# A change to a kernel

A Trainium2 kernel in raw Bass. Each change is traced through the code before it is run; then its result is given, and at the end why.

## The inputs

From the reference program:

~~~python
kernel_name = 'mk_xattn_ffn_d1_seqx_r8_d1c038'
~~~

The reference program's inputs, by name, type and shape:

~~~text
x: float32 [8, 256, 256]
ctx_2048: float32 [8, 1601, 256]
itok_BxS_0_1023: int32 [8, 256]
L0_xattn_W_kvc: float32 [256, 64]
L0_xattn_W_dq: float32 [256, 96]
L0_xattn_W_uq: float32 [96, 2048]
L0_xattn_W_qr: float32 [96, 1024]
L0_xattn_W_uk: float32 [64, 2048]
L0_xattn_W_kr: float32 [64, 64]
L0_xattn_W_uv: float32 [64, 2048]
L0_xattn_W_o: float32 [2048, 256]
L0_ffn_gate_w: float32 [256, 8]
L0_ffn_gate_b: float32 [8]
L0_ffn_expert_w: float32 [8, 256, 256]
L0_ffn_expert_b: float32 [8, 256]
~~~

## The kernel

This version passes the check below. Parts that the changes do not touch are left out, as marked.

~~~python
from contextlib import ExitStack
import numpy as np
import concourse.bass as bass
from concourse import mybir
F32 = mybir.dt.float32
F32R = mybir.dt.float32r
BF16 = mybir.dt.bfloat16
I32 = mybir.dt.int32
ALU = mybir.AluOpType
ACT = mybir.ActivationFunctionType
AX = mybir.AxisListType
P = 128
B, L, D = 8, 256, 256
LK = 1601
H, HD = 16, 128
KVC, QC, R = 64, 96, 64
LOOKBACK = 8
NE, O = 8, 256
# ... lines 19 to 21 left out
DC = D // P
TPB = L // P
TILES = B * TPB
HG = 4
GPT = H // HG
GROUPS = TILES * GPT
SLOTS = TPB * GPT
# ... lines 29 to 34 stand in the diff
        def sb(name, shape, dt=F32):
# ... lines 36 to 41 stand in the diff
        qc_all = sb("qc_all", [QC, B * L])
        wq_hi, wq_lo = sb("wq_hi", [QC, H, P], F32R), sb("wq_lo", [QC, H, P], F32R)
        wo_hi, wo_lo = sb("wo_hi", [P, PAIRS, D], F32R), sb("wo_lo", [P, PAIRS, D], F32R)
        we_hi, we_lo = sb("we_hi", [P, DC, NE * O], F32R), sb("we_lo", [P, DC, NE * O], F32R)
# ... lines 46 to 48 left out
        bias3 = sb("bias3", [3, NE * O], BF16)
        ones3 = sb("ones3", [3, P], BF16)
        ident = sb("ident", [P, P])
# ... lines 52 to 56 left out
        kcat = sb("kcat", [P, B, P])
        kT_all = sb("kT_all", [P, B, P])
        seg_i = sb("seg_i", [P, TILES], I32)
# ... lines 60 to 65 stand in the diff
        def S(name):
            if name not in block_sems:
                block_sems[name] = sem(name)
            return block_sems[name]
# ... lines 70 to 78 stand in the diff
        eq2, eq_cum, eq_in, gt2 = sb("eq2", [P, NE]), sb("eq_cum", [P, NE]), sb("eq_in", [P, NE]), sb("gt2", [P, NE])
        gates = [sb(f"gates{i}", [P, NE]) for i in range(2)]
        eout = [sb(f"eout{i}", [P, 2, O]) for i in range(2)]
        acc = [sb(f"acc{i}", [P, D]) for i in range(2)]
        prep_only = ExitStack()
        def tmp(name, shape, dt=F32):
            return prep_only.enter_context(nc.sbuf_tensor(name, shape, dt))
# ... lines 86 to 93 left out
        eb_r = tmp("eb_r", [16, 2, P])
        in_lo, in_both = tmp("in_lo", [P, TILES]), tmp("in_both", [P, TILES])
        row_ok = tmp("row_ok", [P, 1])
# ... lines 97 to 102 stand in the diff
        mv_all = tmp("mv_all", [P, TILES, 2])
        veps_all = tmp("veps_all", [P, TILES])
        rstd_all = tmp("rstd_all", [P, TILES])
# ... lines 106 to 111 left out
        X_PARTS = [slice(0, TPB), slice(TPB, 6), slice(6, 11), slice(11, TILES)]
# ... lines 113 to 123 left out
        def _(sp):
            def load_x(i):
                ts = X_PARTS[i]
# ... lines 127 to 132 left out
            sp.dma_start(gate_bias[:], gate_b.partition_broadcast(P)).then_inc(S("ld_gate_bias"), 16)
            sp.dma_start(ropeq[:], rope[0:L, :].rearrange("(t p) (a n) -> p t a n", p=P, a=2)).then_inc(S("ld_ropeq"), 16)
            sp.dma_start(wuvT[:], w_uv_t.rearrange("(h p) n -> p h n", p=P)).then_inc(S("ld_wuv"), 16)
            sp.dma_start(wo_raw[:, 0:H // 2, :], w_o[0:H // 2 * HD, :].rearrange("(h p) n -> p h n", p=P)).then_inc(S("ld_wo0"), 16)
            load_x(2)
# ... lines 138 to 143 stand in the diff
            act.dma_start(wkr[:], w_kr).then_inc(S("ld_kv"), 16)
# ... lines 145 to 165 left out
        def _(pool):
# ... lines 167 to 170 left out
            pool.affine_select(out=ident[:], in_=ident[:], compare_op=ALU.not_equal, fill=1.0, base=0,
                               pattern=[[-1, P]], channel_multiplier=1).then_inc(S("ident_done"), 1)
# ... lines 173 to 180 left out
            pool.tensor_tensor(rstd_all[:, 0:TPB], veps_all[:, 0:TPB], half_neg[:, 0:TPB], ALU.pow).then_inc(S("rstd_done"), 1)
            pool.dma_start(eb[:], expert_b.rearrange("e (a n) -> (e a) n", n=P)).then_inc(S("ld_eb_wg"), 16)
# ... lines 183 to 188 stand in the diff
            norm_stats(dve, X_PARTS[0])
            add_eps(dve, X_PARTS[0])
            dve.wait_ge(S("rstd_done"), 1)
            for t in range(TPB):
                dve.tensor_scalar(xn[0][:, t, :], x_all[:, t, :], mv_all[:, t, 0:1], rstd_all[:, t:t + 1],
                                  ALU.subtract, ALU.mult).then_inc(S("xn_done"), 1)
# ... lines 195 to 209 left out
            for i in range(2):
                dve.wait_ge(S("k_mm"), i + 1)
                bs = slice(4 * i, 4 * i + 4)
                rows = bank[i].rearrange("p (b n) -> p b n", b=4)
# ... lines 214 to 289 left out
        def gb(name, shape, dt=F32):
            return general_mem.enter_context(nc.sbuf_tensor(name, shape, dt))
# ... lines 292 to 299 left out
        q_l, q_h, qT_h = gb("q_l", [P, H, P]), gb("q_h", [P, P]), gb("qT_h", [P, P])
# ... lines 301 to 306 stand in the diff
        rope_a = [sb(f"rope_a{i}", [P, HG, R]) for i in range(2)]
# ... lines 308 to 315 left out
        oT_hi = [sb(f"oT_hi{i}", [P, 2, P], F32R) for i in range(2)]
# ... lines 317 to 322 stand in the diff
        general_names = [
            "g_const", "g_rope_ld", "g_ctx_ld", "g_kvT_mm", "g_kvT_sb", "g_rows_mm", "g_rows_nope", "g_rows_parts",
            "g_rows_sb", "g_kT_mm", "g_kT_sb", "g_mask", "g_qc", "g_q_mm", "g_q_parts", "g_q_sb", "g_qh", "g_qhT_mm", "g_qhT_sb",
# ... lines 326 to 339 stand in the diff
        def live(i, end):
            return not isinstance(i, int) or 0 <= i < end
        fold_bank = [B_E, B_Y]
# ... lines 343 to 364 left out
        def late_rstd(pool, i):
            ts = X_PARTS[i]
# ... lines 367 to 386 left out
        def x_columns(act, n):
# ... lines 388 to 391 left out
        def latent(pe, n):
# ... lines 393 to 403 left out
        def we_high(act, n):
            c, cols = expert_piece(n)
# ... lines 406 to 408 left out
        def we_low(pool, n):
            c, cols = expert_piece(n)
            pool.wait_ge(m["we_hi_done"], n + 1)
            pool.tensor_tensor(we_lo[:, c, cols], we_raw[:, c, cols], we_hi[:, c, cols].bitcast(F32), ALU.subtract
                               ).then_inc(m["we_lo_done"], 1)
        FOLDS, EXPERT_PIECES = PAIRS // 2, DC * NE // 2
# ... lines 415 to 422 stand in the diff
            with eng.Fori(2, B - 1) as b:
                for k in range(SLOTS):
# ... lines 425 to 427 left out
        def mm3(pe, out_ap, l_hi, l_lo, r_hi, r_lo, start=True, stop=True):
            pe.matmul(out_ap, l_hi, r_hi, start=start, stop=False)
            pe.matmul(out_ap, l_hi, r_lo, start=False, stop=False)
            return pe.matmul(out_ap, l_lo, r_hi, start=False, stop=stop)
# ... lines 432 to 467 left out
        def general_pe(pe):
# ... lines 469 to 476 left out
            def batch(b):
# ... lines 478 to 483 left out
                for k, _ in CHUNKS:
                    at = KVC * (k % 8)
# ... lines 486 to 495 left out
            def tile(b, j, t):
# ... lines 497 to 525 left out
                for q in range(PAIRS):
                    mm = mm3(pe, B_Y[:, 0:D], oT_hi_l[:, q, :], oT_lo_l[:, q, :], wo_hi[:, q, :], wo_lo[:, q, :],
                             start=(q == 0), stop=(q == PAIRS - 1))
# ... lines 529 to 535 stand in the diff
                    mm = gate_product(pe, c, 0)
                mm.then_inc(m["g_gate_mm"], 1)
                for kc in range(GPT):
                    cols = slice(512 * kc, 512 * kc + 512)
# ... lines 540 to 546 left out
        def general_act(act):
# ... lines 548 to 560 left out
            def tile(b, j, t):
# ... lines 562 to 578 left out
                for e in range(NE):
                    act.wait_ge(m["g_acc"], NE * t + e)
                    act.activation(eout[0][:, 0, :], bank[e // 2][:, O * (e % 2):O * (e % 2) + O], ACT.Relu,
                                   scale=gates[0][:, e:e + 1]).then_inc(m["g_relu"], 1)
# ... lines 583 to 597 left out
        def general_dve(dve, carry_wait, top_two):
# ... lines 599 to 636 left out
            def tile(b, j, t):
# ... lines 638 to 659 left out
                with dve.Fori(0, H) as h:
# ... lines 661 to 674 left out
                    dve.tensor_scalar(sc_l[:, 0:LK], sc_l[:, 0:LK], rec_l[:], None, ALU.mult).then_inc(m["g_prob"], 1)
                    dve.wait_ge(m["g_pv_mm"], n)
                    dve.tensor_copy(o_l[:, bass.ds(KVC * h, KVC)], bank[0][:, 0:KVC]).then_inc(m["g_o_sb"], 1)
                for n in range(2):
                    dve.wait_ge(m["g_oT_hi"], 2 * (t + 1))
# ... lines 680 to 696 stand in the diff
                dve.wait_ge(m["g_gate_mm"], t + 1)
                top_two("g_topk", t)
                dve.tensor_scalar(gates[0][:], gt2[:], 0.5, None, ALU.mult).then_inc(m["g_gates"], 1)
                for e in range(NE):
                    dve.wait_ge(m["g_relu"], NE * t + e + 1)
                    if e == 0:
# ... lines 703 to 709 stand in the diff
        def _(pe):
            def slot(b, k):
                i, g, t = SLOTS * b + k, k % GPT, TPB * b + k // GPT
# ... lines 713 to 759 left out
                if live(i + 1, GROUPS):
# ... lines 761 to 765 left out
                    mm.then_inc(m["qT_done"], 1)
                if g == 3 and live(t - 1, TILES):
                    at_least(pe, "x2n_done", t)
# ... lines 769 to 776 stand in the diff
                    fold_o(pe, 3)
                if piece_of(i - 1, B - 1):
                    at_least(pe, "nope_copied", i + 2)
# ... lines 780 to 795 stand in the diff
                                 start=False, stop=(c == DC - 1))
                    mm.then_inc(m["e_done"], 1)
                if live(i - 1, GROUPS):
# ... lines 799 to 808 left out
                    for odd in range(2):
                        mm = pe.matmul(B_O[KVC * odd:KVC * odd + KVC, 0:D], v_cur[:], pT[q1][:, odd::2, :],
# ... lines 811 to 818 stand in the diff
        def _(act):
            def slot(b, k):
                i, g, t = SLOTS * b + k, k % GPT, TPB * b + k // GPT
# ... lines 822 to 833 left out
                if live(i - 1, GROUPS):
                    at_least(act, "pT_done", i)
                    at_least(act, "pv_done", i - 2)
                    act.copy(pT[1 - r][:], B_PT[:, :].rearrange("p (h n) -> p h n", h=HG)).then_inc(m["pT_sb"], 1)
                if live(i + 1, GROUPS):
                    at_least(act, "qT_done", i + 2)
                    at_least(act, "s_done", i)
                    act.copy(qT[1 - r][:], B_QT[:, :].rearrange("p (h n) -> p h n", h=HG)).then_inc(m["qT_sb"], 1)
# ... lines 842 to 848 stand in the diff
                    at_least(act, "pT_done", i - 1)
# ... lines 850 to 854 left out
                if live(i - 1, GROUPS):
                    at_least(act, "pv_done", i)
                    at_least(act, "y_done", i - 2)
                    act.copy(oT_hi[1 - r][:], B_O[:, 0:D].rearrange("p (q n) -> p q n", q=2)).then_inc(m["oT_hi_done"], 1)
                if piece_of(i, B - 1):
                    x_columns(act, i + 1)
# ... lines 861 to 880 stand in the diff
        def _(pool):
            def slot(b, k):
# ... lines 883 to 893 left out
                def second_norm():
                    if g == 2 and live(t - 1, TILES):
                        at_least(pool, "ln_step", 3 * t)
                        at_least(pool, "x2n_done", t - 1)
                        pool.tensor_tensor(rstd2[:], veps2[:], half_neg[:, 0:1], ALU.pow).then_inc(m["rstd2_done"], 1)
                draining = isinstance(i, int) and i >= GROUPS
# ... lines 900 to 918 stand in the diff
                    at_least(pool, "mask_step", 4 * tq + 1)
                    pool.sem_inc(m["waits_passed"], 1)
                    pool.tensor_scalar(m_after[:], kidx[:], seg_t[:, 0:1], NEG, ALU.is_gt, ALU.mult).then_inc(m["mask_step"], 1)
                if g == 2 and live(tq, TILES):
                    at_least(pool, "mask_step", 4 * tq + 1)
                    pool.sem_inc(m["waits_passed"], 1)
                    pool.tensor_scalar(m_before[:], kidx[:], seg_t[:, 1:2], NEG, ALU.is_lt, ALU.mult).then_inc(m["mask_step"], 1)
                if g == 3 and live(tq, TILES):
                    at_least(pool, "mask_step", 4 * tq + 3)
                    at_least(pool, "score_max", i - 3)
                    pool.tensor_tensor(mask[(k // GPT + 1) % 2][:], m_before[:], m_after[:], ALU.add).then_inc(m["mask_step"], 1)
                if live(i, GROUPS):
                    at_least(pool, "recip_done", i + 1)
                    p = prob[r]
# ... lines 933 to 940 stand in the diff
        def _(dve):
            dve.wait_ge(S("ld_ropeq"), 16)
            dve.wait_ge(S("ld_gate_bias"), 16)
            def carry_wait():
                dve.sem_inc(m["waits_passed"], 1)
            def top_two(step_sem, tile, steps=range(7)):
                n = 6 * tile
                for step in steps:
# ... lines 949 to 957 left out
                    elif step == 2:
                        dve.tensor_scalar(need[:], top8[:, 0:1], top8[:, 1:2], 1.0, ALU.is_equal, ALU.add)
                        dve.tensor_scalar(gt2[:], logit[:], top8[:, 1:2], None, ALU.is_gt)
                        dve.tensor_scalar(eq2[:], logit[:], top8[:, 1:2], None, ALU.is_equal).then_inc(m[step_sem], 1)
                    elif step == 3:
                        dve.tensor_tensor_scan(eq_cum[:], ones8[:], eq2[:], 0.0, ALU.mult, ALU.add).then_inc(m[step_sem], 1)
                    elif step == 4:
                        dve.scalar_tensor_tensor(out=eq_in[:], in0=eq_cum[:], scalar=need[:], in1=eq2[:],
# ... lines 966 to 971 stand in the diff
                bv = b + (k - 1) // SLOTS
                if live(i - 2, GROUPS):
# ... lines 974 to 1002 left out
                if isinstance(i, int) and i in (-1, 0):
# ... lines 1004 to 1014 stand in the diff
                if g == 0 and live(t - 2, TILES):
# ... lines 1016 to 1026 stand in the diff
                    top_two("gate_step", t - 2, [2])
                if g == 1 and live(t - 1, TILES):
                    dve.wait_ge(m["ln_step"], 3 * t - 2)
                    at_least(dve, "x2n_done", t - 1)
                    carry_wait()
# ... lines 1032 to 1046 left out
                    dve.tensor_scalar(veps2[:], mv2[:, 1:2], EPS, None, ALU.add).then_inc(m["ln_step"], 1)
# ... lines 1048 to 1053 left out
                if isinstance(i, int) and i in (-2, -1):
                    late_stats(dve, i + 4)
# ... lines 1056 to 1073 stand in the diff
        def _(sp):
            for r in range(3):
# ... lines 1076 to 1088 stand in the diff
        "gate_w", "gate_b", "expert_w", "expert_b", "rope", "w_kvc_t"]
def rope_table():
    half = R // 2
# ... lines 1092 to 1116 left out
~~~

## The check

Each version is built for the chip and then run in the instruction-level simulator with its race detector on. The run must end, and the outputs must be finite and agree with the reference within bounds. A version can fail by a data race, a semaphore race, a deadlock, NaN or inf, wrong values, a read of memory that it has not written, or a refusal by the build. The simulator fills memory that was never written with NaN and refuses most reads of bytes that still belong to an earlier tile.

## Change 1, to the kernel above

~~~diff
--- before.py
+++ after.py
@@ -29,6 +29,11 @@
 PAIRS = H // 2
 KCH = -(-LK // P)
 BIG = 3e38
+NS = 14
+CAP = NS * P
+ROW = D + 2
+NJ = TPB * NS + NE - 1
+NOWHERE = 8192.0
 def kernel_program(nc, x, ctx_t, itok, w_kvc, w_dq, w_uq_t, w_qr, w_uk_t, w_kr, w_uv_t, w_o,
                    gate_w, gate_b, expert_w, expert_b, rope, w_kvc_t, out):
     with ExitStack() as ctx:
@@ -36,6 +41,8 @@
             return ctx.enter_context(nc.sbuf_tensor(name, shape, dt))
         def sem(name):
             return ctx.enter_context(nc.semaphore(name))
+        slots = nc.dram_tensor("slots", (NE * CAP, ROW), F32)
+        halves = nc.dram_tensor("halves", (2 * NS * P, D), F32)
         psum = ctx.enter_context(nc.psum_tensor("psum", [P, 8 * 512], F32))
         bank = [psum[:, 512 * i:512 * i + 512] for i in range(8)]
         x_all = sb("x_all", [P, TILES, D])
@@ -60,6 +67,11 @@
         seg = sb("seg", [P, TILES, 2])
         half_neg = sb("half_neg", [P, TILES])
         ones8 = sb("ones8", [P, NE])
+        before16, ones16 = sb("before16", [P, P], BF16), sb("ones16", [P, P], BF16)
+        token = sb("token", [P, TILES])
+        region, filled = sb("region", [P, NE]), sb("filled", [P, NE])
+        job_no, block_at = sb("job_no", [P, NJ]), sb("block_at", [P, NS])
+        pad_row = sb("pad_row", [P, ROW])
         flag = sb("flag", [1, 1], I32)
         v_cur = sb("v_cur", [P, KVC])
         block_sems = {}
@@ -70,9 +82,12 @@
         qc_hi = [sb(f"qc_hi{i}", [QC, P], F32R) for i in range(2)]
         qc_lo = [sb(f"qc_lo{i}", [QC, P], F32R) for i in range(2)]
         seg_t = sb("seg_t", [P, 2])
-        x2 = [sb(f"x2_{i}", [P, D]) for i in range(2)]
         st2, mv2, veps2, rstd2 = sb("st2", [P, 6]), sb("mv2", [P, 2]), sb("veps2", [P, 1]), sb("rstd2", [P, 1])
-        x2n = sb("x2n", [P, D])
+        row = [sb(f"row{i}", [P, ROW]) for i in range(2)]
+        chosen16 = sb("chosen16", [P, NE], BF16)
+        place, taken = sb("place", [P, NE]), sb("taken", [P, NE])
+        place_hi, place_sum = sb("place_hi", [P, 1]), sb("place_sum", [P, 1])
+        place_i = [sb(f"place_i{i}", [P, 2], I32) for i in range(2)]
         xT_hi = [sb(f"xT_hi{i}", [P, DC, P], F32R) for i in range(2)]
         xT_lo = [sb(f"xT_lo{i}", [P, DC, P], F32R) for i in range(2)]
         logit, top8, need = sb("logit", [P, NE]), sb("top8", [P, NE]), sb("need", [P, 1])
@@ -97,6 +112,8 @@
         ones_col = tmp("ones_col", [P, 1])
         table_probe = tmp("table_probe", [P, 1])
         kidx_i = tmp("kidx_i", [P, P], I32)
+        token_i, region_i = tmp("token_i", [P, TILES], I32), tmp("region_i", [P, NE], I32)
+        job_no_i, block_at_i = tmp("job_no_i", [P, NJ], I32), tmp("block_at_i", [P, NS], I32)
         tmp("ring_room", [P, 26 * P])
         wdq = tmp("wdq", [P, DC, QC])
         st_all = tmp("st_all", [P, TILES, 6])
@@ -138,6 +155,9 @@
             load_x(3)
             sp.dma_start(wo_raw[:, H // 2:H, :], w_o[H // 2 * HD:H * HD, :].rearrange("(h p) n -> p h n", p=P)).then_inc(S("ld_wo1"), 16)
             sp.dma_start(we_raw[:], expert_w.rearrange("(c p) n -> p c n", p=P)).then_inc(S("ld_we"), 16)
+            sp.wait_ge(S("pad_set"), 2)
+            for e in range(NE):
+                sp.dma_start(slots.ap()[CAP * e:CAP * e + P, :], pad_row[:]).then_inc(S("padded"), 16)
         @prep.scalar
         def _(act):
             act.dma_start(wkvcT[:], w_kvc_t).then_inc(S("ld_kv"), 16)
@@ -183,6 +203,22 @@
             pool.wait_ge(S("veps_done"), 2)
             ts = X_PARTS[1]
             pool.tensor_tensor(rstd_all[:, ts], veps_all[:, ts], half_neg[:, ts], ALU.pow).then_inc(S("rstd_done"), 1)
+            pool.memset(pad_row[:, 0:D], 0.0).then_inc(S("pad_set"), 1)
+            pool.memset(pad_row[:, D:ROW], NOWHERE).then_inc(S("pad_set"), 1)
+            pool.memset(ones16[:], 1.0).then_inc(S("ones16_set"), 1)
+            pool.wait_ge(S("ones16_set"), 1)
+            pool.affine_select(out=before16[:], in_=ones16[:], compare_op=ALU.is_gt, fill=0.0, base=0,
+                               pattern=[[1, P]], channel_multiplier=-1).then_inc(S("before16_done"), 1)
+            pool.iota(token_i[:], [[P, TILES]], base=0, channel_multiplier=1).then_inc(S("counts_up"), 1)
+            pool.iota(region_i[:], [[CAP, NE]], base=0, channel_multiplier=0).then_inc(S("counts_up"), 1)
+            pool.iota(job_no_i[:], [[1, NJ]], base=0, channel_multiplier=0).then_inc(S("counts_up"), 1)
+            pool.iota(block_at_i[:], [[P, NS]], base=0, channel_multiplier=0).then_inc(S("counts_up"), 1)
+            pool.wait_ge(S("counts_up"), 4)
+            pool.tensor_copy(token[:], token_i[:]).then_inc(S("counted"), 1)
+            pool.tensor_copy(region[:], region_i[:]).then_inc(S("counted"), 1)
+            pool.tensor_copy(filled[:], region_i[:]).then_inc(S("counted"), 1)
+            pool.tensor_copy(job_no[:], job_no_i[:]).then_inc(S("counted"), 1)
+            pool.tensor_copy(block_at[:], block_at_i[:]).then_inc(S("counted"), 1)
         @prep.vector
         def _(dve):
             dve.wait_ge(S("ld_x0"), 16)
@@ -301,6 +337,7 @@
         ra_l, rb_l = gb("ra_l", [P, 8, R]), gb("rb_l", [P, 8, R])
         mx_l, sum_l, rec_l = gb("mx_l", [P, 1]), gb("sum_l", [P, 1]), gb("rec_l", [P, 1])
         o_l = gb("o_l", [P, H * KVC])
+        x2_g = gb("x2_g", [P, D])
         oT_hi_l, oT_lo_l = gb("oT_hi_l", [P, PAIRS, P], F32R), gb("oT_lo_l", [P, PAIRS, P], F32R)
         general_mem.close()
         q_sb = [sb(f"q_sb{i}", [P, HG, P]) for i in range(2)]
@@ -317,6 +354,20 @@
         oT_lo = [sb(f"oT_lo{i}", [P, 2, P], F32R) for i in range(2)]
         m_after, m_before = sb("m_after", [P, P]), sb("m_before", [P, P])
         mask = [sb(f"mask{i}", [P, P]) for i in range(2)]
+        wanted = [sb(f"wanted{i}", [P, ROW]) for i in range(4)]
+        jx_hi = [sb(f"jx_hi{i}", [P, DC, P], F32R) for i in range(2)]
+        jx_lo = [sb(f"jx_lo{i}", [P, DC, P], F32R) for i in range(2)]
+        jout = [sb(f"jout{i}", [P, D]) for i in range(4)]
+        jidx = [sb(f"jidx{i}", [P, 1], I32) for i in range(4)]
+        is_high = [sb(f"is_high{i}", [P, 1]) for i in range(4)]
+        counts, blocks, blocks_to = sb("counts", [P, NE]), sb("blocks", [P, NE]), sb("blocks_to", [P, NE])
+        begun = sb("begun", [P, NE, NS])
+        skip_rows, last_row, row_step = sb("skip_rows", [P, NE]), sb("last_row", [P, NE]), sb("row_step", [P, NE])
+        passed, weighed = sb("passed", [P, NJ, NE - 1]), sb("weighed", [P, NJ, NE - 1])
+        job_expert, job_skip, job_last = sb("job_expert", [P, NJ]), sb("job_skip", [P, NJ]), sb("job_last", [P, NJ])
+        job_region = sb("job_region", [P, NJ])
+        job_row, job_cols = sb("job_row", [P, NJ], I32), sb("job_cols", [P, NJ], I32)
+        half = [sb(f"half{i}", [P, NS, D]) for i in range(2)]
         B_Q, B_E, B_QT, B_PT, _, _, B_Y, B_X = bank
         B_S = [bank[4 + i].rearrange("p (h n) -> p h n", h=HG) for i in range(2)]
         B_O = B_X
@@ -326,14 +377,21 @@
             "g_s_mm", "g_masked", "g_max", "g_shifted", "g_exp", "g_rec", "g_prob", "g_pT_mm", "g_pT_sb", "g_pv_mm",
             "g_o_sb", "g_oT_mm", "g_oT_hi", "g_oT_lo", "g_y_mm", "g_ln", "g_rstd", "g_x2n", "g_xT_mm", "g_xT_hi", "g_xT_lo",
             "g_gate_mm", "g_topk", "g_gates", "g_e_mm", "g_relu", "g_acc", "g_stored", "g_carried"]
-        names = general_names + ["q_done", "qT_done", "s_done", "pT_done", "pv_done", "y_done", "xT_done", "gate_done", "e_done",
+        names = ["q_done", "qT_done", "s_done", "pT_done", "pv_done", "y_done", "xT_done", "gate_done", "e_done",
                  "nope_copied", "qT_sb", "exp_done", "pT_sb", "oT_hi_done", "xT_hi_done", "relu_done",
                  "rope_parts", "score_max", "recip_done", "oT_lo_done", "x2_done",
                  "ln_step", "x2n_done", "xT_lo_done", "gates_ready", "gate_step", "logit_part", "qc_split", "mask_step",
                  "v_ready", "x_normed", "x_turned", "x_columns", "latent_mm", "latent_sb", "wo_hi_done",
                  "wo_lo_done", "fold_o_mm", "we_hi_done", "we_lo_done", "qc_hi_done", "waits_passed",
-                 "rope_joined", "prob_normed", "rstd2_done", "acc_step", "out_stored0", "out_stored1"]
+                 "rope_joined", "prob_normed", "rstd2_done", "acc_step", "out_stored0", "out_stored1",
+                 "chosen", "rank_done", "place_step", "placed", "token_set", "sent0", "sent1", "table_step", "table_done",
+                 "ld_job0", "ld_job1", "ld_job2", "ld_job3", "jT_done", "jx_hi_done", "jx_lo_done", "jidx_done", "is_high_done",
+                 "je_done", "jrelu_done", "put0", "put1", "put2", "put3", "half_added", "sum_stored",
+                 *(f"ld_half{i}" for i in range(8))]
         m = {n: sem(n) for n in names}
+        shared = ("latent", "fold", "wo_", "we_", "x_", "waits", "logit", "out_stored", "sent", "ld_", "put", "sum_stored")
+        near_only = [n for n in names if not n.startswith(shared)]
+        m.update({n: m[near] for n, near in zip(general_names, near_only)})
         def at_least(eng, name, n):
             if not isinstance(n, int) or n > 0:
                 eng.wait_ge(m[name], n)
@@ -415,8 +473,15 @@
         def piece_of(i, count):
             return isinstance(i, int) and 0 <= i < count
         main = ctx.enter_context(nc.Block())
-        def expert_bank(f):
-            return B_Q if isinstance(f, int) and f > GROUPS - 8 and f % 2 else B_E
+        EXPERT_BANKS = [B_E, B_Q]
+        JOB_TURNED = [B_QT, B_PT]
+        SUM_PARTS = [slice(4 * n, min(4 * n + 4, NS)) for n in range(4)]
+        def gathered(tile):
+            return not isinstance(tile, int) or tile < NS
+        def dense_group(f):
+            return isinstance(f, int) and GPT * NS <= f < GROUPS
+        def x2_of(tile):
+            return x_all[:, bass.ds(tile, 1), :].rearrange("p a d -> p (a d)")
         def walk(eng, slot):
             for k in range(-3, 2 * SLOTS):
                 slot(k // SLOTS if k > 0 else 0, k % SLOTS if k > 0 else k)
@@ -529,7 +594,7 @@
                 mm.then_inc(m["g_y_mm"], 1)
                 pe.wait_ge(m["g_x2n"], t + 1)
                 for c in range(DC):
-                    mm = pe.transpose(B_X[:, P * c:P * c + P], x2n[:, P * c:P * c + P], ident[:])
+                    mm = pe.transpose(B_X[:, P * c:P * c + P], row[0][:, P * c:P * c + P], ident[:])
                 mm.then_inc(m["g_xT_mm"], 1)
                 pe.wait_ge(m["g_xT_lo"], t + 1)
                 for c in range(DC):
@@ -680,17 +745,17 @@
                     dve.tensor_tensor(oT_lo_l[:, 4 * n:4 * n + 4, :], bank[4 + n][:, :].rearrange("p (q n) -> p q n", q=4),
                                       oT_hi_l[:, 4 * n:4 * n + 4, :].bitcast(F32), ALU.subtract).then_inc(m["g_oT_lo"], 1)
                 dve.wait_ge(m["g_y_mm"], t + 1)
-                dve.tensor_tensor(x2[0][:], B_Y[:, 0:D], x_all[:, bass.ds(t, 1), :].rearrange("p a d -> p (a d)"),
+                dve.tensor_tensor(x2_g[:], B_Y[:, 0:D], x_all[:, bass.ds(t, 1), :].rearrange("p a d -> p (a d)"),
                                   ALU.add).then_inc(m["g_ln"], 1)
                 dve.wait_ge(m["g_ln"], 4 * t + 1)
-                dve.bn_stats(st2[:], x2[0][:]).then_inc(m["g_ln"], 1)
+                dve.bn_stats(st2[:], x2_g[:]).then_inc(m["g_ln"], 1)
                 dve.wait_ge(m["g_ln"], 4 * t + 2)
                 carry_wait()
                 dve.bn_aggr(mv2[:], st2[:]).then_inc(m["g_ln"], 1)
                 dve.wait_ge(m["g_ln"], 4 * t + 3)
                 dve.tensor_scalar(veps2[:], mv2[:, 1:2], EPS, None, ALU.add).then_inc(m["g_ln"], 1)
                 dve.wait_ge(m["g_rstd"], t + 1)
-                dve.tensor_scalar(x2n[:], x2[0][:], mv2[:, 0:1], rstd2[:], ALU.subtract, ALU.mult).then_inc(m["g_x2n"], 1)
+                dve.tensor_scalar(row[0][:, 0:D], x2_g[:], mv2[:, 0:1], rstd2[:], ALU.subtract, ALU.mult).then_inc(m["g_x2n"], 1)
                 dve.wait_ge(m["g_xT_hi"], t + 1)
                 dve.tensor_tensor(xT_lo[0][:], B_X[:, 0:D].rearrange("p (c n) -> p c n", c=DC), xT_hi[0][:].bitcast(F32),
                                   ALU.subtract).then_inc(m["g_xT_lo"], 1)
@@ -703,7 +768,7 @@
                         dve.wait_ge(m["g_stored"], 16 * t)
                     else:
                         dve.wait_ge(m["g_acc"], NE * t + e)
-                    dve.tensor_tensor(acc[0][:], x2[0][:] if e == 0 else acc[0][:], eout[0][:, 0, :], ALU.add
+                    dve.tensor_tensor(acc[0][:], x2_g[:] if e == 0 else acc[0][:], eout[0][:, 0, :], ALU.add
                                       ).then_inc(m["g_acc"], 1)
             tiles(dve, batch, tile)
         @main.tensor
@@ -769,8 +834,9 @@
                     last = i - 1 if not isinstance(i, int) else min(i - 1, GROUPS)
                     at_least(pe, "oT_hi_done", last)
                     at_least(pe, "oT_lo_done", last)
+                    j = (k // GPT - 1) % 2
                     for c in range(DC):
-                        mm = pe.transpose(B_X[:, P * c:P * c + P], x2n[:, P * c:P * c + P], ident[:])
+                        mm = pe.transpose(B_X[:, P * c:P * c + P], row[j][:, P * c:P * c + P], ident[:])
                     mm.then_inc(m["xT_done"], 1)
                 if isinstance(i, int) and i == -1:
                     fold_o(pe, 2)
@@ -780,16 +846,23 @@
                     latent(pe, i)
                 if piece_of(i, B - 1):
                     x_turn(pe, i + 1)
+                if g == 1 and live(t - 2, TILES) and gathered(t - 2):
+                    at_least(pe, "chosen", t - 1)
+                    at_least(pe, "placed", t - 2)
+                    if isinstance(t, int) and t == 2:
+                        pe.wait_ge(m["x_columns"], B - 1)
+                    pe.matmul(B_E[:, 0:NE], before16[:], chosen16[:], start=True, stop=True)
+                    pe.matmul(B_E[:, NE:2 * NE], ones16[:], chosen16[:], start=True, stop=True).then_inc(m["rank_done"], 1)
                 f = i - 8
-                if live(f, GROUPS):
-                    kc, j = (k - 8) % GPT, ((k - 8) // GPT) % 2
-                    at_least(pe, "relu_done", f - 1 if isinstance(f, int) and f > GROUPS - 8 else f)
-                    if isinstance(f, int) and f < GPT:
+                if dense_group(f):
+                    kc, j, fd = f % GPT, (f // GPT) % 2, f - GPT * NS
+                    at_least(pe, "relu_done", fd - 1)
+                    if fd == 0:
                         pe.wait_ge(S("ld_bias3"), 48)
-                        pe.wait_ge(m["x_columns"], B - 1)
-                        pe.wait_ge(m["we_lo_done"], DC * (f + 1))
+                        pe.wait_ge(m["we_lo_done"], EXPERT_PIECES)
+                        pe.wait_ge(m["placed"], NS)
                     cols = slice(512 * kc, 512 * kc + 512)
-                    z = expert_bank(f)
+                    z = EXPERT_BANKS[fd % 2]
                     pe.matmul(z, ones3[:], bias3[:, cols], start=True, stop=False)
                     for c in range(DC):
                         mm = mm3(pe, z, xT_hi[j][:, c, :], xT_lo[j][:, c, :], we_hi[:, c, cols], we_lo[:, c, cols],
@@ -811,8 +884,34 @@
                                        start=True, stop=True)
                     mm.then_inc(m["pv_done"], 1)
             near = pe.value_load(flag[0:1, 0:1], min_val=0, max_val=1)
+            def job_turn(j):
+                pe.wait_ge(m[f"ld_job{j % 4}"], 16 * (j // 4 + 1))
+                at_least(pe, "jx_lo_done", j - 1)
+                for c in range(DC):
+                    mm = pe.transpose(JOB_TURNED[j % 2][:, P * c:P * c + P], wanted[j % 4][:, P * c:P * c + P], ident[:])
+                mm.then_inc(m["jT_done"], 1)
+            def jobs():
+                pe.wait_ge(m["table_done"], 1)
+                for j in range(NJ):
+                    if j == 0:
+                        job_turn(0)
+                    at = pe.value_load(job_cols[0:1, j:j + 1], min_val=0, max_val=O * (NE - 1))
+                    if j + 1 < NJ:
+                        job_turn(j + 1)
+                    pe.wait_ge(m["jx_lo_done"], j + 1)
+                    if j < 2:
+                        pe.wait_ge(m["relu_done"], GROUPS - GPT * NS)
+                    at_least(pe, "jrelu_done", j - 1)
+                    cols = bass.ds(at, O)
+                    z = EXPERT_BANKS[j % 2][:, 0:O]
+                    pe.matmul(z, ones3[:], bias3[:, cols], start=True, stop=False)
+                    for c in range(DC):
+                        mm = mm3(pe, z, jx_hi[j % 2][:, c, :], jx_lo[j % 2][:, c, :], we_hi[:, c, cols], we_lo[:, c, cols],
+                                 start=False, stop=(c == DC - 1))
+                    mm.then_inc(m["je_done"], 1)
             with pe.If(near == 1):
                 walk(pe, slot)
+                jobs()
             with pe.Else():
                 general_pe(pe)
         @main.scalar
@@ -842,7 +941,7 @@
                 if g == 3 and live(t - 1, TILES):
                     j = (k // GPT - 1) % 2
                     at_least(act, "xT_done", t)
-                    at_least(act, "e_done", GPT * (t - 2))
+                    at_least(act, "gate_done", t - 2)
                     act.copy(xT_hi[j][:], B_X[:, 0:D].rearrange("p (c n) -> p c n", c=DC)).then_inc(m["xT_hi_done"], 1)
                 if live(i, GROUPS):
                     at_least(act, "score_max", i + 1)
@@ -861,20 +960,36 @@
                 if piece_of(i, EXPERT_PIECES):
                     we_high(act, i)
                 f = i - 8
-                if live(f, GROUPS):
-                    kc, tile = (k - 8) % GPT, TPB * b + (k - 8) // GPT
-                    j = ((k - 8) // GPT) % 2
-                    at_least(act, "e_done", f + 1)
+                if dense_group(f):
+                    kc, tile, fd = f % GPT, f // GPT, f - GPT * NS
+                    act.wait_ge(m["e_done"], fd + 1)
                     if kc == 0:
-                        at_least(act, "gates_ready", tile + 1)
-                    at_least(act, "acc_step", 2 * (f - 1))
+                        act.wait_ge(m["gates_ready"], tile - NS + 1)
+                    at_least(act, "acc_step", 2 * (fd - 1))
                     for e in range(2):
-                        a = act.activation(eout[r][:, e, :], expert_bank(f)[:, O * e:O * e + O], ACT.Relu,
-                                           scale=gates[j][:, 2 * kc + e:2 * kc + e + 1])
+                        a = act.activation(eout[r][:, e, :], EXPERT_BANKS[fd % 2][:, O * e:O * e + O], ACT.Relu,
+                                           scale=gates[tile % 2][:, 2 * kc + e:2 * kc + e + 1])
                     a.then_inc(m["relu_done"], 1)
+            def job_relu(j):
+                act.wait_ge(m["je_done"], j + 1)
+                at_least(act, f"put{j % 4}", 16 * (j // 4))
+                act.activation(jout[j % 4][:], EXPERT_BANKS[j % 2][:, 0:O], ACT.Relu, scale=0.5).then_inc(m["jrelu_done"], 1)
+            def jobs():
+                for j in range(NJ):
+                    act.wait_ge(m["jT_done"], j + 1)
+                    at_least(act, "je_done", j - 1)
+                    act.copy(jx_hi[j % 2][:], JOB_TURNED[j % 2][:, 0:D].rearrange("p (c n) -> p c n", c=DC)
+                             ).then_inc(m["jx_hi_done"], 1)
+                    if j > 0:
+                        job_relu(j - 1)
+                job_relu(NJ - 1)
+                for n, ts in enumerate(SUM_PARTS):
+                    act.wait_ge(m["half_added"], 2 * n + 2)
+                    act.dma_start(out[ts].rearrange("t p d -> p t d"), x_all[:, ts, :]).then_inc(m["sum_stored"], 16)
             near = act.value_load(flag[0:1, 0:1], min_val=0, max_val=1)
             with act.If(near == 1):
                 walk(act, slot)
+                jobs()
             with act.Else():
                 general_act(act)
         @main.gpsimd
@@ -900,19 +1015,33 @@
                 if draining:
                     second_norm()
                 f = i - 9
-                if live(f, GROUPS):
-                    kc, j = (k - 9) % GPT, ((k - 9) // GPT) % 2
-                    at_least(pool, "relu_done", f + 1)
-                    if kc == 0:
-                        at_least(pool, f"out_stored{j}", 16 * (b + (k - 9) // SLOTS))
-                    else:
-                        at_least(pool, "acc_step", 2 * f)
-                    pool.tensor_tensor(acc[j][:], x2[j][:] if kc == 0 else acc[j][:], eout[1 - r][:, 0, :],
+                if dense_group(f):
+                    kc, j, fd = f % GPT, (f // GPT) % 2, f - GPT * NS
+                    pool.wait_ge(m["relu_done"], fd + 1)
+                    if kc > 0:
+                        pool.wait_ge(m["acc_step"], 2 * fd)
+                    pool.tensor_tensor(acc[j][:], x_all[:, f // GPT, :] if kc == 0 else acc[j][:], eout[1 - r][:, 0, :],
                                        ALU.add).then_inc(m["acc_step"], 1)
-                    at_least(pool, "acc_step", 2 * f + 1)
+                    pool.wait_ge(m["acc_step"], 2 * fd + 1)
                     pool.tensor_tensor(acc[j][:], acc[j][:], eout[1 - r][:, 1, :], ALU.add).then_inc(m["acc_step"], 1)
                 if not draining:
                     second_norm()
+                if g == 2 and live(t - 2, TILES) and gathered(t - 2):
+                    at_least(pool, "x2n_done", t - 1)
+                    pool.sem_inc(m["waits_passed"], 1)
+                    pool.tensor_copy(row[(k // GPT) % 2][:, D:D + 1], token[:, bass.ds(t - 2, 1)]).then_inc(m["token_set"], 1)
+                if g == 3 and live(t - 2, TILES) and gathered(t - 2):
+                    j = (k // GPT) % 2
+                    if isinstance(t, int) and t == 2:
+                        pool.wait_ge(S("padded"), 16 * NE)
+                    at_least(pool, "token_set", t - 1)
+                    at_least(pool, "placed", t - 1)
+                    at_least(pool, "x2n_done", t - 1)
+                    pool.sem_inc(m["waits_passed"], 1)
+                    for high in range(2):
+                        pool.indirect_dma_start(slots.ap(), bass.IndirectOffsetOnAxis(place_i[j][:, high:high + 1], 0),
+                                                row[j][:], None, bounds_check=NE * CAP - 1, oob_is_err=False
+                                                ).then_inc(m[f"sent{j}"], 16)
                 tq = TPB * b + k // GPT + 1
                 if g == 1 and live(tq, TILES):
                     pool.tensor_copy(seg_t[:], seg[:, bass.ds(tq, 1), :].rearrange("p a n -> p (a n)")).then_inc(m["mask_step"], 1)
@@ -933,8 +1062,15 @@
                     pool.tensor_tensor(p[:], p[:], prec[r][:, :].unsqueeze(2).to_broadcast([P, HG, P]),
                                        ALU.mult).then_inc(m["prob_normed"], 1)
             near = pool.value_load(flag[0:1, 0:1], min_val=0, max_val=1)
+            def jobs():
+                for j in range(NJ):
+                    pool.wait_ge(m["jidx_done"], j + 1)
+                    pool.wait_ge(m["jrelu_done"], j + 1)
+                    pool.indirect_dma_start(halves.ap(), bass.IndirectOffsetOnAxis(jidx[j % 4][:, 0:1], 0), jout[j % 4][:], None,
+                                            bounds_check=2 * NS * P - 1, oob_is_err=False).then_inc(m[f"put{j % 4}"], 16)
             with pool.If(near == 1):
                 walk(pool, slot)
+                jobs()
             with pool.Else():
                 general_pool(pool)
         @main.vector
@@ -966,6 +1102,61 @@
                                                  op0=ALU.is_le, op1=ALU.mult).then_inc(m[step_sem], 1)
                     elif step == 5:
                         dve.tensor_tensor(gt2[:], gt2[:], eq_in[:], ALU.add).then_inc(m[step_sem], 1)
+            def job_table():
+                step = m["table_step"]
+                dve.wait_ge(m["placed"], NS)
+                dve.tensor_tensor(counts[:], filled[:], region[:], ALU.subtract).then_inc(step, 1)
+                dve.wait_ge(step, 1)
+                dve.tensor_tensor(begun[:], counts[:, :].unsqueeze(2).to_broadcast([P, NE, NS]),
+                                  block_at[:, :].unsqueeze(1).to_broadcast([P, NE, NS]), ALU.is_gt).then_inc(step, 1)
+                dve.tensor_scalar(last_row[:], counts[:], float(-P), 0.0, ALU.add, ALU.max).then_inc(step, 1)
+                dve.wait_ge(step, 3)
+                dve.tensor_reduce(blocks[:], begun[:], AX.X, ALU.add).then_inc(step, 1)
+                dve.tensor_tensor(last_row[:], last_row[:], region[:], ALU.add).then_inc(step, 1)
+                dve.wait_ge(step, 5)
+                dve.tensor_tensor_scan(blocks_to[:], ones8[:], blocks[:], 0.0, ALU.mult, ALU.add).then_inc(step, 1)
+                dve.tensor_scalar(skip_rows[:], blocks[:], float(-P), float(CAP), ALU.mult, ALU.add).then_inc(step, 1)
+                dve.tensor_tensor(row_step[:, 0:NE - 1], last_row[:, 1:NE], last_row[:, 0:NE - 1], ALU.subtract).then_inc(step, 1)
+                dve.wait_ge(step, 8)
+                shape = [P, NJ, NE - 1]
+                dve.tensor_tensor(passed[:], job_no[:, :].unsqueeze(2).to_broadcast(shape),
+                                  blocks_to[:, 0:NE - 1].unsqueeze(1).to_broadcast(shape), ALU.is_ge).then_inc(step, 1)
+                dve.wait_ge(step, 9)
+                dve.tensor_reduce(job_expert[:], passed[:], AX.X, ALU.add)
+                dve.tensor_tensor(weighed[:], passed[:], skip_rows[:, 0:NE - 1].unsqueeze(1).to_broadcast(shape),
+                                  ALU.mult).then_inc(step, 1)
+                dve.wait_ge(step, 10)
+                dve.tensor_reduce(job_skip[:], weighed[:], AX.X, ALU.add).then_inc(step, 1)
+                dve.wait_ge(step, 11)
+                dve.tensor_tensor(weighed[:], passed[:], row_step[:, 0:NE - 1].unsqueeze(1).to_broadcast(shape),
+                                  ALU.mult).then_inc(step, 1)
+                dve.scalar_tensor_tensor(out=job_skip[:], in0=job_no[:], scalar=float(P), in1=job_skip[:], op0=ALU.mult,
+                                         op1=ALU.add).then_inc(step, 1)
+                dve.wait_ge(step, 13)
+                dve.tensor_reduce(job_last[:], weighed[:], AX.X, ALU.add).then_inc(step, 1)
+                dve.tensor_scalar(job_region[:], job_expert[:], float(CAP), None, ALU.mult)
+                dve.tensor_scalar(job_cols[:], job_expert[:], float(O), None, ALU.mult)
+                dve.wait_ge(step, 14)
+                dve.scalar_tensor_tensor(out=job_row[:], in0=job_last[:], scalar=last_row[:, 0:1], in1=job_skip[:],
+                                         op0=ALU.add, op1=ALU.min).then_inc(m["table_done"], 1)
+            def jobs():
+                dve.wait_ge(m["table_done"], 1)
+                for j in range(NJ):
+                    dve.wait_ge(m[f"ld_job{j % 4}"], 16 * (j // 4 + 1))
+                    at_least(dve, f"put{j % 4}", 16 * (j // 4))
+                    dve.tensor_scalar(is_high[j % 4][:], wanted[j % 4][:, D + 1:ROW], job_region[:, j:j + 1], float(NS * P), ALU.is_lt,
+                                      ALU.mult).then_inc(m["is_high_done"], 1)
+                    dve.wait_ge(m["is_high_done"], j + 1)
+                    dve.tensor_tensor(jidx[j % 4][:], is_high[j % 4][:], wanted[j % 4][:, D:D + 1], ALU.add).then_inc(m["jidx_done"], 1)
+                    dve.wait_ge(m["jx_hi_done"], j + 1)
+                    at_least(dve, "je_done", j - 1)
+                    dve.tensor_tensor(jx_lo[j % 2][:], JOB_TURNED[j % 2][:, 0:D].rearrange("p (c n) -> p c n", c=DC),
+                                      jx_hi[j % 2][:].bitcast(F32), ALU.subtract).then_inc(m["jx_lo_done"], 1)
+                for n, ts in enumerate(SUM_PARTS):
+                    for h in range(2):
+                        dve.wait_ge(m[f"ld_half{2 * n + h}"], 16)
+                        at_least(dve, "half_added", 2 * n + h)
+                        dve.tensor_tensor(x_all[:, ts, :], x_all[:, ts, :], half[h][:, ts, :], ALU.add).then_inc(m["half_added"], 1)
             def slot(b, k):
                 i, g, t = SLOTS * b + k, k % GPT, TPB * b + k // GPT
                 r = k % 2
@@ -1004,11 +1195,8 @@
                     wo_low(dve, 2 * i + 2)
                     wo_low(dve, 2 * i + 3)
                 if g == 1 and live(t - 1, TILES):
-                    j = (k // GPT - 1) % 2
                     at_least(dve, "y_done", GPT * t)
-                    at_least(dve, "acc_step", 2 * GPT * (t - 3) + 1)
-                    dve.tensor_tensor(x2[j][:], B_Y[:, 0:D], x_all[:, bass.ds(t - 1, 1), :].rearrange("p a d -> p (a d)"),
-                                      ALU.add).then_inc(m["x2_done"], 1)
+                    dve.tensor_tensor(x2_of(t - 1), B_Y[:, 0:D], x2_of(t - 1), ALU.add).then_inc(m["x2_done"], 1)
                 if g == 0 and live(t - 2, TILES):
                     at_least(dve, "gate_done", t - 1)
                     top_two("gate_step", t - 2, [0])
@@ -1016,11 +1204,11 @@
                     top_two("gate_step", t - 2, [1])
                 if g == 1 and live(t - 1, TILES):
                     dve.wait_ge(m["x2_done"], t)
-                    dve.bn_stats(st2[:], x2[j][:]).then_inc(m["ln_step"], 1)
+                    carry_wait()
+                    dve.bn_stats(st2[:], x2_of(t - 1)).then_inc(m["ln_step"], 1)
                 if g == 3 and live(t - 1, TILES):
                     j = (k // GPT - 1) % 2
                     at_least(dve, "xT_hi_done", t)
-                    at_least(dve, "e_done", GPT * (t - 2))
                     dve.tensor_tensor(xT_lo[j][:], B_X[:, 0:D].rearrange("p (c n) -> p c n", c=DC), xT_hi[j][:].bitcast(F32),
                                       ALU.subtract).then_inc(m["xT_lo_done"], 1)
                 if g == 0 and live(t - 2, TILES):
@@ -1056,18 +1244,37 @@
                 if piece_of(i + 1, B - 1):
                     x_norm(dve, i + 2)
                 if g == 0 and live(t - 2, TILES):
-                    j = (k // GPT - 2) % 2
                     top_two("gate_step", t - 2, [5, 6])
-                    at_least(dve, "relu_done", GPT * (t - 3))
-                    dve.tensor_scalar(gates[j][:], gt2[:], 0.5, None, ALU.mult).then_inc(m["gates_ready"], 1)
+                    if gathered(t - 2):
+                        dve.tensor_copy(chosen16[:], gt2[:]).then_inc(m["chosen"], 1)
+                    else:
+                        dve.tensor_scalar(gates[t % 2][:], gt2[:], 0.5, None, ALU.mult).then_inc(m["gates_ready"], 1)
                 if g == 2 and live(t - 1, TILES):
                     j = (k // GPT - 1) % 2
                     at_least(dve, "rstd2_done", t)
-                    at_least(dve, "xT_done", t - 1)
-                    dve.tensor_scalar(x2n[:], x2[j][:], mv2[:, 0:1], rstd2[:], ALU.subtract, ALU.mult).then_inc(m["x2n_done"], 1)
+                    at_least(dve, f"sent{j}", 32 * (b + (k // GPT - 1) // 2))
+                    dve.tensor_scalar(row[j][:, 0:D], x2_of(t - 1), mv2[:, 0:1], rstd2[:], ALU.subtract, ALU.mult
+                                      ).then_inc(m["x2n_done"], 1)
+                if g == 2 and live(t - 2, TILES) and gathered(t - 2):
+                    j, n = (k // GPT) % 2, 3 * (t - 2)
+                    at_least(dve, "rank_done", t - 1)
+                    dve.tensor_tensor(place[:], B_E[:, 0:NE], filled[:], ALU.add).then_inc(m["place_step"], 1)
+                    dve.wait_ge(m["place_step"], n + 1)
+                    dve.tensor_tensor(taken[:], place[:], gt2[:], ALU.mult).then_inc(m["place_step"], 1)
+                    dve.wait_ge(m["place_step"], n + 2)
+                    dve.tensor_reduce(place_hi[:], taken[:], AX.X, ALU.max)
+                    dve.tensor_reduce(place_sum[:], taken[:], AX.X, ALU.add).then_inc(m["place_step"], 1)
+                    dve.wait_ge(m["place_step"], n + 3)
+                    dve.tensor_tensor(row[j][:, D + 1:ROW], place_sum[:], place_hi[:], ALU.subtract)
+                    dve.tensor_tensor(place_i[j][:, 0:1], place_sum[:], place_hi[:], ALU.subtract)
+                    dve.tensor_copy(place_i[j][:, 1:2], place_hi[:])
+                    dve.tensor_tensor(filled[:], B_E[:, NE:2 * NE], filled[:], ALU.add).then_inc(m["placed"], 1)
+                if isinstance(i, int) and i == GROUPS - 1:
+                    job_table()
             near = dve.value_load(flag[0:1, 0:1], min_val=0, max_val=1)
             with dve.If(near == 1):
                 walk(dve, slot)
+                jobs()
             with dve.Else():
                 general_dve(dve, carry_wait, top_two)
         @main.sync
@@ -1076,13 +1283,29 @@
                 sp.dma_start(bias3[r:r + 1, :], eb3[:, r, :]).then_inc(S("ld_bias3"), 16)
             near = sp.value_load(flag[0:1, 0:1], min_val=0, max_val=1)
             with sp.If(near == 1):
-                with sp.Fori(0, B) as b:
-                    for j in range(TPB):
-                        sp.wait_ge(m["acc_step"], 2 * GPT * (TPB * b + j) + 2 * GPT)
-                        sp.dma_start(out[bass.ds(TPB * b + j, 1)].rearrange("a p d -> p (a d)"),
-                                     acc[j][:]).then_inc(m[f"out_stored{j}"], 16)
+                sp.wait_ge(S("padded"), 16 * NE)
                 for j in range(TPB):
-                    sp.wait_ge(m[f"out_stored{j}"], 16 * B)
+                    sp.wait_ge(m[f"sent{j}"], 32 * (NS // TPB))
+                sp.wait_ge(m["table_done"], 1)
+                for j in range(NJ):
+                    at = sp.value_load(job_row[0:1, j:j + 1], min_val=0, max_val=NE * CAP - P)
+                    at_least(sp, "jT_done", j - 3)
+                    at_least(sp, "jidx_done", j - 3)
+                    sp.dma_start(wanted[j % 4][:], slots.ap()[bass.ds(at, P), :]).then_inc(m[f"ld_job{j % 4}"], 16)
+                    if j in (4, 5):
+                        n = j - 4
+                        sp.wait_ge(m["acc_step"], 2 * GPT * (n + 1))
+                        sp.dma_start(out[NS + n], acc[n][:]).then_inc(m[f"out_stored{n}"], 16)
+                for j in range(4):
+                    sp.wait_ge(m[f"put{j}"], 16 * len(range(j, NJ, 4)))
+                for n, ts in enumerate(SUM_PARTS):
+                    for h in range(2):
+                        rows = slice(P * (NS * h + ts.start), P * (NS * h + ts.stop))
+                        sp.dma_start(half[h][:, ts, :], halves.ap()[rows, :].rearrange("(t p) d -> p t d", p=P)
+                                     ).then_inc(m[f"ld_half{2 * n + h}"], 16)
+                for n in range(TPB):
+                    sp.wait_ge(m[f"out_stored{n}"], 16)
+                sp.wait_ge(m["sum_stored"], 16 * len(SUM_PARTS))
             with sp.Else():
                 general_sp(sp)
 _INS = ["x", "ctx_t", "itok", "w_kvc", "w_dq", "w_uq_t", "w_qr", "w_uk_t", "w_kr", "w_uv_t", "w_o",
~~~

### Trace

1. Hunks in order.
- Constants: NS=14, CAP=1792, ROW=258, NJ=35, NOWHERE=8192.
- DRAM `slots` [14336,258] and `halves` [3584,256].
- SBUF: before16, ones16, token, region, filled, job_no, block_at, pad_row; `x2`/`x2n` replaced by `row`, chosen16, place, place_i.
- Prep SP writes eight pad blocks; prep Pool builds constants.
- Near-path buffers (wanted, jx, jout, half, job tables) added after `general_mem.close()`; general path gets `x2_g`.
- Semaphores: general names alias near-only names.
- Slots: x2 added in place in `x_all`; B_E carries ranks; dense experts only for f in 56..63.
- Pool scatters rows into `slots`; after the walk 35 jobs gather, compute and scatter into `halves`; then sums and stores.

2. Is every general name mapped? The printed pieces give 8+11+10+11+8 = 48 general names. Near-only names, after removing the `shared` prefixes, number 49 (q_done through half_added). The zip therefore covers all 48. The two sets are used in opposite branches of `flag`, and helper names such as `waits_passed`, `logit_part` and `we_*` stay separate.

3. Constants. `before16` keeps 1 where j - p > 0, so matmul output m sums tokens k < m: an exclusive rank. `ones16` gives the column count on every partition. iota results pass `counts_up` 4 before the copies, all inside prep. `pad_set` 2 precedes the pad DMAs, and Pool waits `padded` 128 = 16*8 at t == 2, before the first scatter. The pads share one semaphore, but only the full total is waited on.

4. Ranks in B_E. First trip t=2, i=9: PE waits `chosen` 1, `x_columns` 7, then writes columns 0:8 and 8:16. The second `start=True` clears the first product's written bits, but the Trainium skill's PSUM page says only bits are cleared, not data, and nothing accumulates there later. For t=3 PE waits `placed` 1, after DVE's last read of B_E. `chosen16` is rewritten at the next g == 0, after DVE waited `rank_done`. Dense fd=0 waits `placed` 14, so B_E is free.

5. Places. place = rank + filled, with filled starting at 1792*e; taken keeps two entries; max and sum-max give high and low. A place of 0 in expert 0 still yields low = 0. `place_hi` has no increment, but the following reduce increments `place_step`, and n+3 is waited. `filled` is read before being rewritten, and the last write carries `placed`, after the `place_i` writes.

6. Does dropping the `xT_done` wait leave `row` open? Tile T waits `sent{T%2}` at 32*(T//2). T=2 needs 32: tile 0's two scatters. T=14 needs 224: tiles 0..12 even, seven of them. Those scatters follow `placed`, which follows gate and transpose of the same tile, so the PE read is ordered too. `place_i` of tile T-2's parity was freed one tile earlier by the same wait. Column D is written by Pool after `x2n_done`, column D+1 by DVE, both before the scatter's waits `token_set` and `placed`. No deadlock: tile T-2's scatter sits at i=4T+3, the wait at i=4T+6.

7. In-place x2. `dve.tensor_tensor(x2_of(t - 1), B_Y[:, 0:D], x2_of(t - 1), ALU.add)` has one PSUM input and identical in/out patterns. `bn_stats` waits `x2_done`. Readers of x_all for norm one are tiles 2..15 at i ≤ 6 on DVE itself, and tile 0 is rewritten at i=5, tile 1 at 9, so no later reader of raw tiles shows in printed lines.

8. Dense part: f=56..63, i=64..71. gates index t%2 equals tile%2 (16→0, 17→1); `gates_ready` 1 and 2. PE waits relu fd-1 with two banks; ACT waits acc_step 2(fd-1) for eout parity; Pool waits 2fd. acc[0] and acc[1] each serve one tile and are stored after acc_step 8 and 16. `xT_hi` waits `gate_done` t-2, covering the previous user of the buffer; tiles 14 and 15 are never overwritten. Walk's drain is partly left out, but Pool's f=63 needs i=72, as the previous bound `live(f, GROUPS)` did.

9. job_table. Steps: counts 1; begun, last_row 2-3; blocks, last_row 4-5; scan, skip_rows, row_step 6-8; passed 9; weighed 10; job_skip 11; weighed and job_skip 12-13; job_last 14. Every wait matches. Blocks total at most 28+7=35=NJ. Job row = min(start, last_row). With count 100, last_row is the region start, and rows 100..127 are pad rows. With count 448, blocks start at 0, 128, 256 and 320: all written rows. So no unwritten read.

10. Jobs by hand. j=0: SP loads after sent 224 and table_done; PE transposes into B_QT, whose last copy PE itself waited on earlier (left out). j=4: SP waits jT_done 1, jidx_done 1 before refilling wanted[0]; ACT waits put0 16 before jout[0]; DVE likewise for jidx[0]. j=34: z=B_E waits jrelu_done 33, job 32's relu. Bank j%2 of JOB_TURNED waits jx_lo_done j-1. PE's job_turn(j+1) needs jx_lo_done j, produced before it; no cycle. SP's wait at j=4 on acc_step comes from dense work that PE finishes before jobs.

11. Indices: is_high = (low place < region)*1792; pads give 8192 or 9984, above 3583 and dropped. Each token is written in both halves, so all 3584 rows exist before SP reads them, after put totals 9,9,9,8 times 16.

12. Do two jobs write the same row? Yes: with count 448 blocks at 256 and 320 share 64 rows, and surplus jobs repeat the last block. Put j and put j+1 have no semaphore between them. The DMA page says same-queue DMAs are unordered, so two writes of the same bytes can be in flight. The values are the same, computed from the same row and weights, so the result does not depend on order. Whether a detector reports it depends on how it treats scatters on one Pool queue, which the printed lines do not show. A whole-tensor view would also object to the two disjoint scatters per tile.

13. Final sums: `half_added` orders both adds, ACT stores after 2n+2, SP waits `sum_stored` 64 and both `out_stored`. Relu scaled by 0.5 matches the gate. Space: growth is about 28 KiB for `half` plus some 20 KiB, and the total cannot be formed. Register use by 35 `value_load`s is not settled here.

14. Weighing: every printed wait count, index and buffer reuse closes. The riskiest access is the overlapping scatter into `halves`, harmless in value, with the later read closed by `sp.wait_ge(m[f"put{j}"], 16 * len(range(j, NJ, 4)))`. The forecast is a pass, with a reported race on `halves` the main alternative and space or registers behind it.

Verdict before the run: it passes the check (chance of passing: 63 in 100).

### Result

The version failed with a data race.

~~~text
RaceCondition: Single-core race (core 0)
WRITE(halves) without proper synchronization with prior op WRITE(halves) that updates put2 to 16, but this WRITE only waited on put2 >= 0. Both are SDMA packets (numbered per (queue, engine) ring, over the whole run, in the order their producers registered them): prior is packet #34 on SWDGE queue 0 (qPoolDynamic) engine 15; current is packet #35 on SWDGE queue 0 (qPoolDynamic) engine 0: different SDMA engines of one queue, and nothing but a waited semaphore orders packets across engines. Remedy: wait the earlier DMA's semaphore before issuing the later one, or keep every packet of one destina [cut]
Prior Instruction I-5378 :  PL DMACopy out=[dt.float32@halves_set:[[256, 3584], [1, 256]]] in=[dt.float32@jout2_set:[[256, 128], [1, 256]], dt.int32@jidx2_set:[[1, 128], [1, 1]], R[Pool_val_3583_5376]] queue=qPoolDynamic mode=Copy oob_is_err=False cce_op=AluOpType.bypass single_packet=False ant_dge_precooked=False  update:S[put2]+=16
Current Instruction I-5383 :  PL DMACopy out=[dt.float32@halves_set:[[256, 3584], [1, 256]]] in=[dt.float32@jout3_set:[[256, 128], [1, 256]], dt.int32@jidx3_set:[[1, 128], [1, 1]], R[Pool_val_3583_5381]] queue=qPoolDynamic mode=Copy oob_is_err=False cce_op=AluOpType.bypass single_packet=False ant_dge_precooked=False  update:S[put3]+=16
~~~

## Trying a fix

Step 12 found this fault: unordered scatters into `halves` whose blocks can share rows. The prior write, counted on `put2`, carries `jout2`; the current one carries `jout3`, adjacent slots, on engines 15 and 0. Equal values do not order the writes; a wait on the previous job's scatter does.

~~~diff
--- before.py
+++ after.py
@@ -1067,4 +1067,5 @@
                     pool.wait_ge(m["jidx_done"], j + 1)
                     pool.wait_ge(m["jrelu_done"], j + 1)
+                    at_least(pool, f"put{(j - 1) % 4}", 16 * ((j + 3) // 4))
                     pool.indirect_dma_start(halves.ap(), bass.IndirectOffsetOnAxis(jidx[j % 4][:, 0:1], 0), jout[j % 4][:], None,
                                             bounds_check=2 * NS * P - 1, oob_is_err=False).then_inc(m[f"put{j % 4}"], 16)
~~~

Pool now issues scatter j only after scatter j-1 has landed, so by induction every earlier write of `halves` is complete. The count is 0 at j=0, 16 on `put0` at j=1, 16 on `put3` at j=4 and 32 on `put0` at j=5. Pool waits only for DMAs already issued, so no cycle arises. The two `slots` scatters of a tile name disjoint rows and need nothing. The remaining risk is a fault in the final sums that the stop hid. Chance of passing: 87 in 100.

The patched version passed the check.

The pass confirms that ordering the scatters into `halves` by completion ends the reported race; the patched version was not run on a chip. The added wait cures the fault but orders more than it must: neighbouring jobs with disjoint rows now wait too, so the overlap of one job's scatter with the next is given up. Gathers and matmuls of later jobs may still run beside it. Sending each row once would be another cure.

## Why change 1 failed

The deciding rule is that sharing a queue does not order the packets of two DMAs across SDMA engines; the message states it, and the Trainium skill's DMA page agrees. Here no wait on the earlier scatter's completion semaphore stood between the two. Before the change no row was at stake: each tile of `out` was stored once, by a plain DMA of its own, and neither `halves` nor clipped blocks existed. On a chip, both writes carry the same row through the same weights, so equal bytes would likely be stored either way: the checker objects.

The trace in hindsight. Step 12 reached the very overlap, with the right arithmetic, and then closed it with "The values are the same" and "the result does not depend on order". Equal values were taken as an answer to a race, although the check as stated fails a version for a data race as such, alongside wrong values. The step had itself cited that same-queue DMAs are unordered. It then left open whether scatters on one Pool queue are reported, although the printed `jobs()` loop on Pool showed no wait on the previous `put`, and `bounds_check` drops only pads.

Its remark that a whole-tensor view would also object to the two disjoint scatters per tile holds for such a view, but the patched version keeps that pair into `slots` with no wait between them and passes. So the checker likely goes by the rows actually written.

Step 14 consequently ranked the overlap as "harmless in value" and chose a pass. Its sentence "every printed wait count, index and buffer reuse closes" is false for `halves`, where no wait stood between scatters that can share rows. Step 11 covers only whether all 3584 rows exist, not whether each is written once.

To carry over. When several DMAs write through computed indices, check that no two of them write the same row without a completion wait between them; clipped start rows and repeated blocks are two ways in which they can. Equal values do not excuse the overlap under a race detector.
